# A change to a kernel

A Trainium2 kernel in Tile for eight cores. Each change is traced through the code before it is run; then its result is given, and at the end why.

## The inputs

From the reference program:

~~~python
kernel_name = 'mk_prb_d2_jaxref_r4_36f51a'
~~~

The reference program's inputs, by name, type and shape, before any split over the cores:

~~~text
L0_attn_x: bfloat16 [1, 2048, 512]
L0_attn_wq: bfloat16 [512, 512]
L0_attn_wk: bfloat16 [512, 128]
L0_attn_wv: bfloat16 [512, 128]
L0_attn_wo: bfloat16 [512, 512]
L0_ffn_W_up: bfloat16 [2048, 512]
L0_ffn_W_gate: bfloat16 [2048, 512]
L0_ffn_W_down: bfloat16 [512, 2048]
L1_attn_Wq: bfloat16 [512, 512]
L1_attn_bq: bfloat16 [512]
L1_attn_Wk: bfloat16 [512, 512]
L1_attn_bk: bfloat16 [512]
L1_attn_Wv: bfloat16 [512, 512]
L1_attn_bv: bfloat16 [512]
L1_attn_Wg: bfloat16 [512, 512]
L1_attn_bg: bfloat16 [512]
L1_ffn_Wa: bfloat16 [512, 1536]
L1_ffn_Wp: bfloat16 [512, 512]
L1_ffn_w_std: bfloat16 [16]
L1_ffn_w_rec: bfloat16 [16]
~~~

## The kernel

This version passes the check below. Parts that the changes do not touch are left out, as marked.

~~~python
import math
import ml_dtypes
import numpy as np
import concourse.bass as bass
from concourse import mybir
from concourse.kernels.custom_comms.mesh import (
    tile_mesh_allgather_device,
    tile_mesh_alltoall_device,
)
F32 = mybir.dt.float32
BF = mybir.dt.bfloat16
FH = mybir.dt.float16
# ... lines 13 to 16 left out
GROUPS = [list(range(8))]
# ... lines 18 to 37 left out
def bc(ap, axis, n):
    a = ap.unsqueeze(axis)
    shape = list(a.shape)
    shape[axis] = n
    return a.to_broadcast(shape)
def kernel(tc, ins, outs):
    nc = tc.nc
    out = outs[0]
    x = ins["L0_attn_x"]
    V, S, P, T = nc.vector, nc.scalar, nc.gpsimd, nc.tensor
    eye = np.eye(128, dtype=np.float32)
    idx = np.arange(128)
    upper = (idx[:, None] <= idx[None, :]).astype(np.float32)
    freq = 10000.0 ** (-(np.arange(8, dtype=np.float32) * (2.0 / 16)))
    phase = np.arange(2048, dtype=np.float32)[:, None] * freq[None, :]
    low = np.concatenate([np.arange(64), np.arange(64)])
    mS, mT = np.where(upper.T > 0, 0.0, -1e30), np.where(upper > 0, 0.0, -1e30)
    c_bf = nc.inline_tensor(
        np.concatenate([eye[low], eye[low + 64], mS[low], mS[low + 64], mT[low], mT[low + 64], mS, mT,
                        np.ones((128, 128)), (idx[:, None] == 0) * np.ones((128, 128)), upper], 1).astype(ml_dtypes.bfloat16), name="c_bf")
    c_id = nc.inline_tensor(eye.astype(ml_dtypes.bfloat16), name="c_id")
    c_fh = nc.inline_tensor(eye.astype(np.float16), name="c_fh")
    rope_t = np.repeat(np.stack([np.cos(phase), np.sin(phase)], 1).astype(np.float32), 2, axis=2)
    rope_t = rope_t.reshape(16, 128, 32).transpose(1, 0, 2).reshape(128, 512)
    c_f32 = nc.inline_tensor(
        np.ascontiguousarray(np.concatenate([upper, np.ones((128, 128)), eye, rope_t], 1).astype(np.float32)), name="c_f32")
    from contextlib import ExitStack
    with ExitStack() as es:
        pool = lambda name, bufs: es.enter_context(tc.tile_pool(name=name, bufs=bufs))
        cp = pool("const", 1)
# ... lines 68 to 75 stand in the diff
        def mm():
            return pmm.tile([128, 512], F32, name="mm")
        def mmh(dt):
            return pmm.tile([128, 4, 128], dt, name="mm")
        cid = cp.tile([128, 128], BF, name="cid")
        cfh = cp.tile([128, 128], FH, name="cfh")
        cbf = cp.tile([128, 1408], BF, name="cbf")
# ... lines 83 to 116 stand in the diff
        nc.sync.dma_start(out=cfh[:], in_=c_fh[:, :])
        idb = cid[:]
        h_e0, h_e1, h_s0, h_s1, h_t0, h_t1, maskS, maskST, onesb, e0, m01 = (cbf[:, i * 128:(i + 1) * 128] for i in range(11))
        idh = cfh[:]
        tri, ones32, id32 = (cf[:, i * 128:(i + 1) * 128] for i in range(3))
        ropet = cf[:, 384:896].rearrange("p (t c f) -> p t c f", t=16, c=2)
        wl = [cp.tile([128, 512], BF, name=f"wl{i}") for i in range(2)]
        for i, nm in enumerate("qkvg"):
            nc.sync.dma_start(out=wl[i // 2][64 * (i % 2):64 * (i % 2) + 64, :], in_=ins["L1_attn_W" + nm][:, :])
        brow = cp.tile([128, 256], BF, name="brow")
        wa = ins["L1_ffn_Wa"].rearrange("(k p) n -> p k n", p=128)
        was = cp.tile([128, 4, 192], BF, name="was")
        for o, w, base_ in ((0, 48, 0), (48, 48, 384), (96, 64, 768), (160, 16, 1280), (176, 16, 1408)):
            nc.sync.dma_start(out=was[:, :, o:o + w], in_=wa[:, :, bass.ds(pid * w + base_, w)])
        wsr = cp.tile([128, 2, 2], BF, name="wsr")
        nc.sync.dma_start(out=wsr[:, 0, :], in_=ins["L1_ffn_w_std"][:].partition_broadcast(128))
        nc.sync.dma_start(out=wsr[:, 1, :], in_=ins["L1_ffn_w_rec"][:].partition_broadcast(128))
        wo = cp.tile([128, 4, 512], BF, name="wo")
        nc.sync.dma_start(out=wo[:], in_=ins["L0_attn_wo"].rearrange("(k p) n -> p k n", p=128))
        wp = cp.tile([128, 4, 512], BF, name="wp")
        nc.sync.dma_start(out=wp[:], in_=ins["L1_ffn_Wp"].rearrange("(k p) n -> p k n", p=128))
        qT0 = [None] * 4
        qT1 = [None] * 4
        kT0 = [cp.tile([128, 512], BF, name=f"kT0_{c}") for c in range(4)]
        v0 = [cp.tile([128, 4, 17], FH, name=f"v0_{c}") for c in range(4)]
        kT1 = [cp.tile([128, 2, 512], BF, name=f"kT1_{c}") for c in range(4)]
        v1 = [cp.tile([128, 4, 2, 33], FH, name=f"v1_{c}") for c in range(4)]
        den = cp.tile([128, 4, 2, 4, 2], F32, name="den")
# ... lines 145 to 151 stand in the diff
            P.memset(ka0[c][:], 0.0)
            P.memset(ka0[c][:, :, :, 48:49], 1.0)
            if c == 0:
                zer = cp.tile([128, 256], FH, name="zer")
                P.memset(zer[:], 0.0)
                for c_ in range(4):
                    P.memset(v0[c_][:, :, 16:17], 1.0)
        def late_memsets():
# ... lines 160 to 167 stand in the diff
                P.memset(v1[c][:, :, :, 32:33], 1.0)
            for pc in (1, 2):
                z = 4 - slot(pc + 1)
                P.memset(osnd[pc][:, z:z + 4, :], 0.0)
                P.memset(snds[pc][:, z:z + 4, :], 0.0)
        I32 = mybir.dt.int32
        def ln_stats(src, nm, rs):
            n = len(src)
            st = p2.tile([128, 4, 6], F32, name="bnst")
            mv = p2.tile([128, 4, 2], F32, name="bnmv")
            for t in range(n):
                V.bn_stats(out=st[:, t, :], in_=src[t])
                V.bn_aggr(out=mv[:, t, :], in_=st[:, t, :])
            V.tensor_scalar(nm, mv[:, :n, 0], -1.0, None, ALU.mult)
            ve = p2.tile([128, 4], F32, name="ve")
            V.tensor_scalar(ve[:, :n], mv[:, :n, 1], EPS, None, ALU.add)
            yi = p2.tile([128, 4], I32, name="yi")
            yj = p2.tile([128, 4], I32, name="yj")
            V.tensor_single_scalar(yi[:, :n], ve[:, :n].bitcast(I32), 1, ALU.logical_shift_right)
            V.tensor_scalar(yj[:, :n], yi[:, :n], -1.0, float(0x5F3759DF), ALU.mult, ALU.add)
            y = yj[:, :n].bitcast(F32)
            ta = p2.tile([128, 4], F32, name="ta")
            yb = p2.tile([128, 4], F32, name="yb")
            for dst in (yb[:, :n], rs):
                V.tensor_tensor(ta[:, :n], y, y, ALU.mult)
                V.scalar_tensor_tensor(ta[:, :n], ta[:, :n], -0.5, ve[:, :n], ALU.mult, ALU.mult)
                V.scalar_tensor_tensor(dst, ta[:, :n], 1.5, y, ALU.add, ALU.mult)
# ... lines 195 to 198 left out
        def own_stats():
            ln_stats([xo[:, i, :] for i in range(2)], ost[:, 0:2], ost[:, 2:4])
            tile_mesh_allgather_device(tc, allst[:], ost[:], "R p f -> S p R f", replica_groups=GROUPS, stream="s")
# ... lines 202 to 208 left out
        def shift0(ch, sq, rs, qa):
            ns = p2.tile([128, 4, 5], F32, name="ns0")
            V.tensor_reduce(ns[:], sq[:].rearrange("p t (h d) -> p t h d", h=5), AX.X, ALU.add)
            r2 = p2.tile([128, 4], F32, name="r20")
            V.tensor_tensor(r2[:], rs, rs, ALU.mult)
            V.tensor_tensor(ns[:], ns[:], bc(r2[:], 2, 5), ALU.mult)
            km = p2.tile([128, 1], F32, name="km0")
# ... lines 216 to 218 left out
            kx = cp.tile([1, 1], F32, name=f"kx{ch}")
            V.reduce_max(kx[:], ps[0:1, 0:128], axis=AX.X)
            if ch:
                V.tensor_tensor(kx[:], kx[:], kmax[ch - 1][:], ALU.max)
            kmax[ch] = kx
            ps = mm()
            T.matmul(ps[:, 0:1], lhsT=ones32[0:1, :], rhs=kx[:], start=True, stop=True)
            kb = p2.tile([128, 1], F32, name="kb0")
            V.tensor_copy(kb[:], ps[:, 0:1])
            b2 = p2.tile([128, 4, 4], F32, name="b20")
            V.tensor_scalar(b2[:], ns[:, :, 0:4], kb[:, 0:1], None, ALU.mult)
            bi = p2.tile([128, 4, 4], I32, name="bi0")
            V.tensor_single_scalar(bi[:], b2[:].bitcast(I32), 1, ALU.logical_shift_right)
            bj = p2.tile([128, 4, 4], I32, name="bj0")
            V.tensor_scalar(bj[:], bi[:], float(0x1FBB4F2E), None, ALU.add)
            bb = bj[:].bitcast(F32)
            c1 = p2.tile([128, 4, 4], F32, name="c10")
# ... lines 236 to 242 stand in the diff
                if not mode["exact"]:
                    ln_stats([xc[:, t, :] for t in range(4)], nm, rs)
                    col_sums()
            else:
# ... lines 247 to 253 stand in the diff
                    T.transpose(ps[:, k, :], xc[:, t, k * 128:(k + 1) * 128], idb)
                (S.copy if first else V.tensor_copy)(xT[:, :, t * 128:(t + 1) * 128], ps[:])
            ps = mm()
            for t in range(4):
                for k in range(4):
                    T.matmul(ps[:, t * 96:(t + 1) * 96], lhsT=xT[:, k, t * 128:(t + 1) * 128], rhs=wqkv[:, k, :], start=k == 0, stop=k == 3)
            qkv = p2.tile([128, 4, 96], F32, name="qkv")
            for t in range(4):
                V.scalar_tensor_tensor(qkv[:, t, :], csum[:], nm[:, t:t + 1], ps[:, t * 96:(t + 1) * 96], ALU.mult, ALU.add)
            qk = qkv[:, :, 0:80]
            sq = p1.tile([128, 4, 80], F32, name="sq0")
            if not mode["exact"]:
                if first:
                    S.activation(sq[:], qk, ACT.Square)
                else:
                    P.tensor_tensor(sq[:], qk, qk, ALU.mult)
            E = V
            rt = p2.tile([128, 4, 2, 16], F32, name="ropers")
            E.tensor_tensor(rt[:].rearrange("p t c f -> p t (c f)"), ropet[:, ch * 4:ch * 4 + 4].rearrange("p t c f -> p t (c f)"), bc(rs, 2, 32), ALU.mult)
            q5 = qk.rearrange("p t (h d) -> p t h d", h=5)
            t1 = p1.tile([128, 4, 80], F32, name="ropec")
            t2 = p1.tile([128, 4, 80], F32, name="ropes")
            V.tensor_tensor(t1[:].rearrange("p t (h d) -> p t h d", h=5), q5, bc(rt[:, :, 0, :], 2, 5), ALU.mult)
            E.tensor_tensor(t2[:].rearrange("p t (h d) -> p t h d", h=5), q5, bc(rt[:, :, 1, :], 2, 5), ALU.mult)
            rot = p2.tile([128, 4, 80], F32, name="rot")
            rv, c_, s_ = (a[:].rearrange("p t (f c) -> p t f c", c=2) for a in (rot, t1, t2))
            V.tensor_tensor(rv[:, :, :, 0], c_[:, :, :, 0], s_[:, :, :, 1], ALU.subtract)
            V.tensor_tensor(rv[:, :, :, 1], c_[:, :, :, 1], s_[:, :, :, 0], ALU.add)
            qa, ka = qa0[ch], ka0[ch]
            q4 = rot[:, :, 0:64].rearrange("p t (h d) -> p t h d", h=4)
            k4 = rot[:, :, 64:80]
            V.tensor_copy(ka[:, :, 0, 0:16], k4)
            V.tensor_tensor(ka[:, :, 0, 32:48], k4, ka[:, :, 0, 0:16], ALU.subtract)
            E.tensor_copy(ka[:, :, 0, 16:32], ka[:, :, 0, 0:16])
            V.tensor_copy(ka[:, :, 1, 0:48], ka[:, :, 0, 0:48])
            V.tensor_copy(qa[:, :, :, 0:16], q4)
            V.tensor_copy(qa[:, :, :, 32:48], qa[:, :, :, 0:16])
            V.tensor_tensor(qa[:, :, :, 16:32], q4, qa[:, :, :, 0:16], ALU.subtract)
            if mode["exact"]:
                V.memset(qa[:, :, :, 48:49], 0.0)
            else:
                shift0(ch, sq, rs, qa)
                if first:
                    V.memset(qa[:, 0, :, 48:49], 0.0)
            E.tensor_tensor(v0[ch][:, :, 0:16], qkv[:, :, 80:96], bc(rs, 2, 16), ALU.mult)
            for pr in range(2):
                ps = mmh(BF)
                for t in range(4):
                    T.transpose(ps[:, t, :], qa[:, t, 2 * pr:2 * pr + 2, :].rearrange("p h c -> p (h c)"), idb)
                (S.copy if first else V.tensor_copy)(qT0[ch][:, pr, :], ps[:].rearrange("p t r -> p (t r)"))
            ps = mmh(BF)
            for t in range(4):
                T.transpose(ps[:, t, :], ka[:, t].rearrange("p h c -> p (h c)"), idb)
            (S.copy if first else V.tensor_copy)(kT0[ch][:], ps[:].rearrange("p t r -> p (t r)"))
        def first_rows():
            qa = qa0[0]
            for r in range(2):
                rr = slice(r * 64, r * 64 + 64)
                ps = mm()
                for pr in range(2):
                    o = ps[:, pr * 128:pr * 128 + 128]
                    T.matmul(o, lhsT=qT0[0][rr, pr, 0:128], rhs=kT0[0][rr, 0:128], start=True, stop=False)
                    T.matmul(o, lhsT=h_e0[rr, :], rhs=h_s0[rr, :], start=False, stop=False)
                    T.matmul(o, lhsT=h_e1[rr, :], rhs=h_s1[rr, :], start=False, stop=True)
                qd = qa[:, 0].rearrange("p (a r) c -> p a r c", r=2)
                V.tensor_reduce(qd[:, :, r, 48:49], ps[:, 0:256].rearrange("p (a k) -> p a k", a=2), AX.X, ALU.max, negate=True)
            ps = mmh(BF)
# ... lines 321 to 326 stand in the diff
            else:
                heads, qT, kT, vv, qa, vw = 1, qT1, kT1, v1, qa1, 33
            rows = 128 // heads
            mcol = 48 if layer == 0 else 96
            nk = 4 * b + 4
            def kT_ap(r, c):
                return kT[c][r * rows:(r + 1) * rows, :] if layer == 0 else kT[c][:, slab, :]
            if not exact:
                qm = qT[b][:, slab, :]
            else:
                for ti in range(4):
                    for r in range(heads):
                        mp = p4.tile([128, 5], F32, name="mp")
                        n = 0
                        for c in range(b + 1):
                            w = 512 if c < b else 128 * (ti + 1)
                            ps = mm()
                            T.matmul(ps[:, :w], lhsT=qT[b][r * rows:(r + 1) * rows, slab, ti * 128:(ti + 1) * 128], rhs=kT_ap(r, c)[:, :w],
                                     start=True, stop=c < b)
                            if c == b and layer == 1:
                                T.matmul(ps[:, w - 128:w], lhsT=idb, rhs=maskS, start=False, stop=True)
                            if c == b and layer == 0:
                                rr = slice(r * 64, r * 64 + 64)
                                T.matmul(ps[:, w - 128:w], lhsT=h_e0[rr, :], rhs=h_s0[rr, :], start=False, stop=False)
                                T.matmul(ps[:, w - 128:w], lhsT=h_e1[rr, :], rhs=h_s1[rr, :], start=False, stop=True)
                            V.reduce_max(mp[:, n:n + 1], ps[:, :w], axis=AX.X)
# ... lines 353 to 358 stand in the diff
                    T.transpose(ps[:, t, :], src, idb)
                qmt = p2.tile([128, 512], BF, name="qm")
                V.tensor_copy(qmt[:], ps[:].rearrange("p t r -> p (t r)"))
                qm = qmt[:]
            pv = ppv.tile([128, 4, heads, vw], F32, name="pv")
# ... lines 364 to 369 left out
            if layer == 0:
                order = list(range(nk)) if exact or b else [1, 2, 3, 0]
                for j in order:
                    d = j - 4 * b
                    pe_mask = exact or j == 0
# ... lines 375 to 381 stand in the diff
                            T.matmul(st[:, r, c0:c0 + 128], lhsT=h_e0[rr, :], rhs=h_t0[rr, :], start=False, stop=False)
                            T.matmul(st[:, r, c0:c0 + 128], lhsT=h_e1[rr, :], rhs=h_t1[rr, :], start=False, stop=True)
                    p_ = pt_pool.tile([128, 2, 512], FH if exact else BF, name="pt")
                    S.activation(p_[:, :, c0:], st[:, :, c0:], ACT.Exp, scale=0.25)
                    if d >= 0 and not pe_mask:
# ... lines 387 to 392 stand in the diff
                    p_ = pt_pool.tile([128, 2, 512], FH, name="pt")
                    for jj in range(2):
# ... lines 395 to 401 stand in the diff
                    if j0 < 4 * b:
# ... lines 403 to 408 stand in the diff
                V.tensor_scalar(rec[:], pv[:, :, :, vw - 1:vw], 1e-30, None, ALU.max)
                V.reciprocal(rec[:], rec[:])
            else:
                V.reciprocal(rec[:], pv[:, :, :, vw - 1:vw])
            V.tensor_tensor(dst, pv[:, :, :, 0:vw - 1], rec[:].to_broadcast([128, 4, heads, vw - 1]), ALU.mult)
        ffn = {}
        PIECE = (0, 0, 1, 2)
        F8 = mybir.dt.float8e4
        def slot(ch):
# ... lines 418 to 424 stand in the diff
            V.memset(sums[:], 0.0)
            for i in range(3):
                junk = p2.tile([128, 1024], BF, name="tmp2k")
                S.activation(junk[:], wraw[:, i * 1024:(i + 1) * 1024], ACT.Abs, accum_out=sums[:, i:i + 1])
            tile_mesh_allgather_device(tc, allsums[:], sums[:], "R p f -> S p R f", replica_groups=GROUPS, stream="s")
        def ffn_weights():
            ps = mm()
            T.matmul(ps[:, 0:32], lhsT=ones32, rhs=allsums[:].rearrange("p r f -> p (r f)"), start=True, stop=True)
            sc = cp.tile([128, 4], F32, name="fsc")
            V.tensor_reduce(sc[:], ps[:, 0:32].rearrange("p (r f) -> p f r", r=8), AX.X, ALU.add)
            V.tensor_scalar(sc[:], sc[:], 1.0 / (2048 * 512), 1e-8, ALU.mult, ALU.add)
            th = cp.tile([128, 2, 4], F32, name="fth")
            V.tensor_scalar(th[:, 0, :], sc[:], 0.5, None, ALU.mult)
            V.tensor_scalar(th[:, 1, :], sc[:], -0.5, None, ALU.mult)
            osc = cp.tile([128, 1], F32, name="osc")
            V.tensor_tensor(osc[:], sc[:, 0:1], sc[:, 1:2], ALU.mult)
            V.tensor_tensor(osc[:], osc[:], sc[:, 2:3], ALU.mult)
            V.tensor_scalar(osc[:], osc[:], 0.5, None, ALU.mult)
            ffn["osc"] = osc
            ffn["hup"] = th[:, 0, 0:1]
            for i in range(3):
                neg = p2.tile([128, 1024], BF, name="tmp2k")
                q = cp.tile([128, 1024], BF, name=f"x1_{i}")
                wf = wraw[:, i * 1024:(i + 1) * 1024]
# ... lines 449 to 467 stand in the diff
                V.tensor_scalar(xn[:], xo[:, i, :], ost[:, i:i + 1], ost[:, 2 + i:3 + i], ALU.add, ALU.mult)
                ps = mmh(FH)
# ... lines 470 to 496 stand in the diff
        def prep1():
            for i in range(2):
                ps = mmh(BF)
                for k in range(4):
# ... lines 501 to 526 stand in the diff
            of = o_rcv[:].rearrange("p r c -> p (r c)")
            for k in range(4):
                T.transpose(ps[:, k, :], of[:, k * 128:(k + 1) * 128], idh)
            oT = p2.tile([128, 4, 128], FH, name="oT")
            V.tensor_copy(oT[:], ps[:])
            acc = mm()
            for k in range(4):
                T.matmul(acc[:], lhsT=oT[:, k, :], rhs=wo[:, k, :], start=k == 0, stop=k == 3)
            x1[pc] = cp.tile([128, 512], F32, name=f"x1_{pc}")
            V.tensor_tensor(x1[pc][:], base[:, 1 if pc else 0, :], acc[:], ALU.add)
            st = p2.tile([128, 2], F32, name="midst")
            ln_stats([x1[pc][:]], st[:, 0:1], st[:, 1:2])
            xn = p2.tile([128, 512], FH, name="xn")
            V.tensor_scalar(xn[:], x1[pc][:], st[:, 0:1], st[:, 1:2], ALU.add, ALU.mult)
            ps = mmh(FH)
            for k in range(4):
# ... lines 543 to 557 stand in the diff
                for k in range(4):
                    T.matmul(ps[:, 0:448], lhsT=every[:, R, k * 128:(k + 1) * 128], rhs=w1[:, k, :], start=k == 0, stop=False)
                T.matmul(ps[:, 0:256], lhsT=e0, rhs=brow[:], start=False, stop=True)
                (V.tensor_copy if ch < 2 else S.copy)(pr[:, t, :], ps[:, 0:448])
# ... lines 562 to 568 stand in the diff
            for t in range(4):
                first = kv_state["n"] == 0
                T.matmul(cum[:, t * 64:(t + 1) * 64], lhsT=tri, rhs=kv[:, t, :], start=True, stop=first)
# ... lines 572 to 594 stand in the diff
                    ps = mmh(BF)
                    for t in range(4):
                        T.transpose(ps[:, t, :], src[:, t, h, :], idb)
                    (V.tensor_copy if ch < 2 else S.copy)(dst[:, h, :], ps[:].rearrange("p t r -> p (t r)"))
        def tail(pc, rcv):
            ps = mmh(FH)
            for k in range(4):
                T.transpose(ps[:, k, :], rcv[:, 1, 2 * k:2 * k + 2, :].rearrange("p r c -> p (r c)"), idh)
            yT = p2.tile([128, 4, 128], FH, name="oT")
            V.tensor_copy(yT[:], ps[:])
            acc = mm()
# ... lines 606 to 616 stand in the diff
        orcv = [None] * 3
        snds = [cp.tile([128, 8, 128], FH, name=f"snd{pc}") for pc in range(3)]
        rcvs = [None] * 3
# ... lines 620 to 637 stand in the diff
            dall = cp.tile([128, 8], F32, name="dall")
            tile_mesh_allgather_device(tc, dall[:], dmin[:], "R p f -> S p (R f)", replica_groups=GROUPS, stream="s")
            V.tensor_reduce(dmin[:], dall[:], AX.X, ALU.min)
            ps = mm()
# ... lines 642 to 646 left out
            V.tensor_copy(fl[:], dfl[:, 1:2])
            return nc.values_load(fl[0:1, 0:1], min_val=0, max_val=1)
        def run(exact):
            mode["exact"] = exact
# ... lines 651 to 695 stand in the diff
            run(True)
~~~

## The check

Each version is built for the chip and then run in the instruction-level simulator with its race detector on. The run must end, and the outputs must be finite and agree with the reference within bounds. A version can fail by a data race, a semaphore race, a deadlock, NaN or inf, wrong values, a read of memory that it has not written, or a refusal by the build. The simulator fills memory that was never written with NaN and refuses most reads of bytes that still belong to an earlier tile. Tile gives a tile its slot at its first write; tiles of one tag take their slots in the order in which the code first writes them, while other ready work may be reordered; a deadlock over slots is found when the kernel is built.

## Change 1, to the kernel above

~~~diff
--- before.py
+++ after.py
@@ -68,8 +68,8 @@
         p1 = pool("work1", 1)
         p2 = pool("work2", 2)
         p4 = pool("work4", 4)
-        p8 = pool("big", 5)
-        pt_pool = pool("pt", 7)
+        p16 = pool("big", 3)
+        pt_pool = pool("pt", 6)
         pst = es.enter_context(tc.psum_pool(name="pst", bufs=2))
         pmm = es.enter_context(tc.psum_pool(name="pmm", bufs=3))
         ppv = es.enter_context(tc.psum_pool(name="ppv", bufs=1))
@@ -83,34 +83,34 @@
         cf = cp.tile([128, 896], F32, name="cf")
         wqkv = cp.tile([128, 4, 96], BF, name="wqkv")
         xs = {}
-        def load_x(c2, halves):
-            t = p8.tile([128, 8, 512], BF, name="big8")
-            xr = x[0, c2 * 1024:(c2 + 1) * 1024, :].rearrange("(t p) d -> p t d", p=128)
-            for h in range(halves):
-                w = 8 // halves
-                nc.sync.dma_start(out=t[:, w * h:w * h + w], in_=xr[:, w * h:w * h + w])
-            xs[c2] = t
+        def big(shape, dt):
+            t = p16.tile([128, 8192], dt, name="big16")
+            n = int(np.prod(shape))
+            v = t[:, 0:n]
+            names = "abc"[:len(shape)]
+            return v.rearrange("p (" + " ".join(names) + ") -> p " + " ".join(names), **dict(zip(names, shape)))
+        def load_x(parts):
+            if 0 in parts:
+                xs[0] = big((16, 512), BF)
+            for a, b in ((0, 2), (2, 4), (4, 8), (8, 12), (12, 16)):
+                if a in parts:
+                    nc.sync.dma_start(out=xs[0][:, a:b], in_=x[0, a * 128:b * 128, :].rearrange("(t p) d -> p t d", p=128))
         S.dma_start(out=cid[:], in_=c_id[:, :])
         S.dma_start(out=wqkv[:, :, 0:64], in_=ins["L0_attn_wq"].rearrange("(k p) n -> p k n", p=128))
         S.dma_start(out=wqkv[:, :, 64:80], in_=ins["L0_attn_wk"].rearrange("(k p) n -> p k n", p=128))
         S.dma_start(out=wqkv[:, :, 80:96], in_=ins["L0_attn_wv"].rearrange("(k p) n -> p k n", p=128))
-        xs0 = p8.tile([128, 8, 512], BF, name="big8")
-        xs[0] = xs0
-        xr = x[0, 0:1024, :].rearrange("(t p) d -> p t d", p=128)
-        for h in range(2):
-            nc.sync.dma_start(out=xs0[:, 2 * h:2 * h + 2], in_=xr[:, 2 * h:2 * h + 2])
+        load_x((0, 2))
         nc.sync.dma_start(out=cbf[:], in_=c_bf[:, :])
         S.dma_start(out=cf[:], in_=c_f32[:, :])
         pid = nc.sync.partition_id()
         xo = cp.tile([128, 2, 512], BF, name="xo")
         for i in range(2):
             nc.sync.dma_start(out=xo[:, i, :], in_=x[0, bass.ds(pid * 128 + 1024 * i, 128), :])
-        wraw = p8.tile([128, 3072], BF, name="big8")
+        wraw = cp.tile([128, 3072], BF, name="wraw")
         wup = wraw[:, 0:1024].rearrange("p (a b) -> p a b", a=2)
         wgt = wraw[:, 1024:2048].rearrange("p (a b) -> p a b", a=2)
         wdn = wraw[:, 2048:3072].rearrange("p (a b) -> p a b", a=4)
-        nc.sync.dma_start(out=xs0[:, 4:8], in_=xr[:, 4:8])
-        load_x(1, 2)
+        load_x((4, 8, 12))
         nc.sync.dma_start(out=wup, in_=ins["L0_ffn_W_up"].rearrange("(e p) d -> p e d", p=128))
         nc.sync.dma_start(out=wgt, in_=ins["L0_ffn_W_gate"].rearrange("(e p) d -> p e d", p=128))
         nc.sync.dma_start(out=wdn, in_=ins["L0_ffn_W_down"].rearrange("(k p) e -> p k e", p=128))
@@ -145,7 +145,7 @@
         mode = {"exact": False}
         qa0 = [cp.tile([128, 4, 4, 64], BF, name=f"qa0_{c}") for c in range(2)] * 2
         ka0 = [cp.tile([128, 4, 2, 64], BF, name=f"ka0_{c}") for c in range(2)] * 2
-        qa1 = [cp.tile([128, 4, 2, 128], BF, name=f"qa1_{c}") for c in range(2)] * 2
+        qa1 = [cp.tile([128, 4, 2, 128], BF, name=f"qa1_{c}") for c in range(4)]
         ka1 = [cp.tile([128, 4, 2, 128], BF, name=f"ka1_{c}") for c in range(2)] * 2
         for c in range(2):
             P.memset(qa0[c][:], 0.0)
@@ -160,8 +160,9 @@
             P.memset(brow[:], 0.0)
             for i, nm in enumerate("qkvg"):
                 nc.sync.dma_start(out=brow[0:1, 64 * i:64 * i + 64], in_=ins["L1_attn_b" + nm][:].unsqueeze(0))
+            for c in range(4):
+                V.memset(qa1[c][:], 0.0)
             for c in range(2):
-                P.memset(qa1[c][:], 0.0)
                 P.memset(ka1[c][:], 0.0)
                 P.memset(ka1[c][:, :, :, 96:97], 1.0)
             for c in range(4):
@@ -236,7 +237,7 @@
             V.tensor_scalar(c1[:], bb, -1.04, 320.0, ALU.mult, ALU.add)
             V.scalar_tensor_tensor(qa[:, :, :, 48], bb, -0.2, c1[:], ALU.mult, ALU.min)
         def front0(ch):
-            xc = xs[ch // 2][:, 4 * (ch % 2):4 * (ch % 2) + 4, :]
+            xc = xs[0][:, 4 * ch:4 * ch + 4, :]
             first = ch == 0
             if first:
                 nm, rs = st0[:, 0:4], st0[:, 4:8]
@@ -247,7 +248,7 @@
                 s0, hi = (4 * ch) % 8, ch // 2
                 nm, rs = allst[:, s0:s0 + 4, hi], allst[:, s0:s0 + 4, 2 + hi]
             qT0[ch] = cp.tile([128, 2, 512], BF, name=f"qT_{ch}")
-            xT = p2.tile([128, 4, 512], BF, name="xT")
+            xT = p1.tile([128, 4, 512], BF, name="xT")
             for t in range(4):
                 ps = mmh(BF)
                 for k in range(4):
@@ -321,6 +322,7 @@
             for pr in range(2):
                 T.transpose(ps[:, pr, :], qa[:, 0, 2 * pr:2 * pr + 2, :].rearrange("p h c -> p (h c)"), idb)
             V.tensor_copy(qT0[0][:, :, 0:128], ps[:, 0:2, :])
+        anchor = {}
         def attn(layer, b, slab, dst, exact=True):
             if layer == 0:
                 heads, qT, kT, vv, qa, vw = 2, qT0, kT0, v0, qa0, 17
@@ -353,6 +355,7 @@
                             n += 1
                         qs = qa[b][:, ti, 2 * slab + r, :] if layer == 0 else qa[b][:, ti, slab, :]
                         V.tensor_reduce(qs[:, mcol:mcol + 1], mp[:, :n], AX.X, ALU.max, negate=True)
+                    yield
                 ps = mmh(BF)
                 for t in range(4):
                     src = qa[b][:, t, 2 * slab:2 * slab + 2, :].rearrange("p h c -> p (h c)") if layer == 0 else qa[b][:, t, slab, :]
@@ -375,7 +378,7 @@
                     c0 = 128 * d if d > 0 else 0
                     st = pst.tile([128, 2, 512], F32, name="st")
                     for r in range(2):
-                        T.matmul(st[:, r, c0:], lhsT=kT_ap(r, j // 4)[:, (j % 4) * 128:(j % 4) * 128 + 128], rhs=qm[r * 64:(r + 1) * 64, c0:], start=True, stop=d < 0 or not pe_mask)
+                        anchor["pe"] = T.matmul(st[:, r, c0:], lhsT=kT_ap(r, j // 4)[:, (j % 4) * 128:(j % 4) * 128 + 128], rhs=qm[r * 64:(r + 1) * 64, c0:], start=True, stop=d < 0 or not pe_mask)
                     if d >= 0 and pe_mask:
                         for r in range(2):
                             rr = slice(r * 64, r * 64 + 64)
@@ -387,6 +390,7 @@
                         V.tensor_tensor(p_[:, :, c0:c0 + 128], p_[:, :, c0:c0 + 128], bc(m01, 1, 2), ALU.mult)
                     for r in range(2):
                         pv_add(j, r, p_[:, r, :], order)
+                    yield
             else:
                 for j0 in range(0, nk, 2):
                     st = pst.tile([128, 2, 512], F32, name="st")
@@ -395,7 +399,7 @@
                         j = j0 + jj
                         d = j - 4 * b
                         c0 = 128 * d if d > 0 else 0
-                        T.matmul(st[:, jj, c0:], lhsT=kT_ap(0, j // 4)[:, (j % 4) * 128:(j % 4) * 128 + 128], rhs=qm[:, c0:], start=True, stop=d < 0)
+                        anchor["pe"] = T.matmul(st[:, jj, c0:], lhsT=kT_ap(0, j // 4)[:, (j % 4) * 128:(j % 4) * 128 + 128], rhs=qm[:, c0:], start=True, stop=d < 0)
                         if d >= 0:
                             T.matmul(st[:, jj, c0:c0 + 128], lhsT=idb, rhs=maskST, start=False, stop=True)
                             S.activation(p_[:, jj, c0:], st[:, jj, c0:], ACT.Exp)
@@ -403,6 +407,7 @@
                         S.activation(p_[:], st[:], ACT.Exp)
                     for jj in range(2):
                         pv_add(j0 + jj, 0, p_[:, jj, :], list(range(nk)))
+                    yield
             rec = p2.tile([128, 4, heads, 1], F32, name=f"rec{layer}")
             if not exact:
                 V.tensor_copy(den[:, b, slab].unsqueeze(3), pv[:, :, :, vw - 1:vw])
@@ -418,7 +423,6 @@
             return (0, 4, 0, 4)[ch]
         allsums = cp.tile([128, 8, 4], F32, name="fsums")
         wq8 = {}
-        wm = cp.tile([128, 6, 512], BF, name="wm")
         base = cp.tile([128, 2, 512], F32, name="base")
         def ffn_sums():
             sums = cp.tile([128, 4], F32, name="fsum")
@@ -449,19 +453,27 @@
                 V.tensor_scalar(neg[:], wf, th[:, 1, i:i + 1], None, ALU.is_lt)
                 V.scalar_tensor_tensor(q[:], wf, th[:, 0, i:i + 1], neg[:], ALU.is_gt, ALU.subtract)
                 ffn[i] = q
-            n = 0
-            for i, e in ((0, 0), (1, 0), (0, 1), (1, 1), (2, 0), (2, 1)):
-                ps = mmh(BF)
-                for k in range(4):
-                    c = e * 512 + k * 128 if i < 2 else k * 256 + e * 128
-                    T.transpose(ps[:, k, :], ffn[i][:, c:c + 128], idb)
-                m_ = wm[:, n, :]
-                n += 1
-                V.tensor_copy(m_, ps[:].rearrange("p k c -> p (k c)"))
-                w8 = p8.tile([128, 8, 512], BF, name="big8")
-                tile_mesh_allgather_device(tc, w8[:], m_, "R p f -> S p R f", replica_groups=GROUPS, stream="w")
-                wq8[i, e] = w8
-        def ffn_rows():
+            wm = cp.tile([128, 3, 1024], BF, name="wraw")
+            for i in range(3):
+                for e in range(2):
+                    ps = mmh(BF)
+                    for k in range(4):
+                        c = e * 512 + k * 128 if i < 2 else k * 256 + e * 128
+                        T.transpose(ps[:, k, :], ffn[i][:, c:c + 128], idb)
+                    V.tensor_copy(wm[:, i, e * 512:(e + 1) * 512], ps[:].rearrange("p k c -> p (k c)"))
+            for i in range(2):
+                wq8[i] = big((8, 1024), BF)
+            ffn["wm"] = wm
+            with tc.collective(replica_groups=GROUPS, shared_outs=[wq8[0], wq8[1]], sems=1, stream="w") as cc:
+                (recv,) = cc.sems
+                inc = 0
+                for i in range(2):
+                    inc += cc.remote_dma_broadcast_einops(wq8[i], wm[:, i, :], remote_sem=recv, repeat="R p f -> S p R f")
+                cc.wait_inc(recv, inc, acquire=[wq8[0], wq8[1]])
+        def ffn_send_down():
+            wq8[2] = big((8, 1024), BF)
+            tile_mesh_allgather_device(tc, wq8[2], ffn["wm"][:, 2, :], "R p f -> S p R f", replica_groups=GROUPS, stream="w")
+        def ffn_up():
             xnT = cp.tile([128, 4, 256], FH, name="xnT")
             for i in range(2):
                 xn = p2.tile([128, 512], FH, name="xn")
@@ -470,27 +482,30 @@
                 for k in range(4):
                     T.transpose(ps[:, k, :], xn[:, k * 128:(k + 1) * 128], idh)
                 V.tensor_copy(xnT[:, :, i * 128:(i + 1) * 128], ps[:])
-            hid = cp.tile([128, 2, 8, 256], BF, name="hid")
+            hid = p1.tile([128, 4096], BF, name="pr1")[:].rearrange("p (e r c) -> p e r c", e=2, r=8)
+            ffn["hid"] = hid
             for e in range(2):
                 for R in range(0, 8, 2):
                     up = mm()
                     for r in range(2):
                         for k in range(4):
-                            T.matmul(up[:, r * 256:(r + 1) * 256], lhsT=wq8[0, e][:, R + r, k * 128:(k + 1) * 128], rhs=xnT[:, k, :], start=k == 0, stop=k == 3)
+                            T.matmul(up[:, r * 256:(r + 1) * 256], lhsT=wq8[0][:, R + r, e * 512 + k * 128:e * 512 + (k + 1) * 128], rhs=xnT[:, k, :], start=k == 0, stop=k == 3)
                     th = p1.tile([128, 512], F32, name="ftanh")
                     S.activation(th[:], up[:], ACT.Tanh, scale=ffn["hup"])
-                    sl = p2.tile([128, 512], F32, name="fsl")
+                    sl = p2.tile([128, 512], F32, name="tmp2k")
                     V.scalar_tensor_tensor(sl[:], th[:], 1.0, up[:], ALU.add, ALU.mult)
                     gt = mm()
                     for r in range(2):
                         for k in range(4):
-                            T.matmul(gt[:, r * 256:(r + 1) * 256], lhsT=wq8[1, e][:, R + r, k * 128:(k + 1) * 128], rhs=xnT[:, k, :], start=k == 0, stop=k == 3)
+                            T.matmul(gt[:, r * 256:(r + 1) * 256], lhsT=wq8[1][:, R + r, e * 512 + k * 128:e * 512 + (k + 1) * 128], rhs=xnT[:, k, :], start=k == 0, stop=k == 3)
                     V.tensor_tensor(hid[:, e, R:R + 2].rearrange("p e r -> p (e r)"), sl[:], gt[:], ALU.mult)
+                    yield
+        def ffn_down():
             for i in range(2):
                 dn = mm()
                 for e in range(2):
                     for R in range(8):
-                        T.matmul(dn[:], lhsT=hid[:, e, R, i * 128:(i + 1) * 128], rhs=wq8[2, e][:, R, :], start=R + e == 0, stop=R + e == 8)
+                        T.matmul(dn[:], lhsT=ffn["hid"][:, e, R, i * 128:(i + 1) * 128], rhs=wq8[2][:, R, e * 512:(e + 1) * 512], start=R + e == 0, stop=R + e == 8)
                 V.scalar_tensor_tensor(base[:, i, :], dn[:], ffn["osc"][:, 0:1], xo[:, i, :], ALU.mult, ALU.add)
         w1 = cp.tile([128, 4, 448], BF, name="w1")
         cs1 = cp.tile([128, 2, 32], F32, name="cs1")
@@ -501,26 +516,26 @@
                     T.transpose(ps[:, k, :], wl[i][:, k * 128:(k + 1) * 128], idb)
                 V.tensor_copy(w1[:, :, i * 128:(i + 1) * 128], ps[:])
             ra = cp.tile([128, 2, 2], F32, name="ra")
-            P.tensor_scalar(ra[:, 0, :], wsr[:, 1, :], 0.1, None, ALU.is_gt)
-            P.tensor_scalar(ra[:, 1, :], ra[:, 0, :], -1.0, 1.0, ALU.mult, ALU.add)
+            V.tensor_scalar(ra[:, 0, :], wsr[:, 1, :], 0.1, None, ALU.is_gt)
+            V.tensor_scalar(ra[:, 1, :], ra[:, 0, :], -1.0, 1.0, ALU.mult, ALU.add)
             sq = cp.tile([128, 2, 2], F32, name="sq1")
-            P.tensor_scalar(sq[:], wsr[:], 1e-8, None, ALU.max)
+            V.tensor_scalar(sq[:], wsr[:], 1e-8, None, ALU.max)
             for h in range(2):
                 ql = was[:, :, 160 + 8 * h:168 + 8 * h]
                 kl = was[:, :, 176 + 8 * h:184 + 8 * h]
-                P.tensor_copy(w1[:, :, 256 + 32 * h:280 + 32 * h], was[:, :, 24 * h:24 * h + 24])
-                P.tensor_copy(w1[:, :, 320 + 32 * h:344 + 32 * h], was[:, :, 48 + 24 * h:72 + 24 * h])
+                V.tensor_copy(w1[:, :, 256 + 32 * h:280 + 32 * h], was[:, :, 24 * h:24 * h + 24])
+                V.tensor_copy(w1[:, :, 320 + 32 * h:344 + 32 * h], was[:, :, 48 + 24 * h:72 + 24 * h])
                 t = p1.tile([128, 4, 4, 8], F32, name="seltmp")
-                P.tensor_scalar(t[:, 0], kl, ra[:, 0, h:h + 1], None, ALU.mult)
-                P.tensor_scalar(t[:, 1], ql, ra[:, 1, h:h + 1], None, ALU.mult)
-                P.tensor_scalar(t[:, 2], ql, ra[:, 0, h:h + 1], None, ALU.mult)
-                P.tensor_scalar(t[:, 3], kl, ra[:, 1, h:h + 1], None, ALU.mult)
-                P.tensor_tensor(w1[:, :, 280 + 32 * h:288 + 32 * h], t[:, 0], t[:, 1], ALU.add)
-                P.tensor_tensor(w1[:, :, 344 + 32 * h:352 + 32 * h], t[:, 2], t[:, 3], ALU.add)
+                V.tensor_scalar(t[:, 0], kl, ra[:, 0, h:h + 1], None, ALU.mult)
+                V.tensor_scalar(t[:, 1], ql, ra[:, 1, h:h + 1], None, ALU.mult)
+                V.tensor_scalar(t[:, 2], ql, ra[:, 0, h:h + 1], None, ALU.mult)
+                V.tensor_scalar(t[:, 3], kl, ra[:, 1, h:h + 1], None, ALU.mult)
+                V.tensor_tensor(w1[:, :, 280 + 32 * h:288 + 32 * h], t[:, 0], t[:, 1], ALU.add)
+                V.tensor_tensor(w1[:, :, 344 + 32 * h:352 + 32 * h], t[:, 2], t[:, 3], ALU.add)
                 isq = 1.0 / math.sqrt(32.0)
                 for (o, a, w) in ((0, 0, 24), (24, 1, 8)):
-                    P.tensor_scalar(cs1[:, h, o:o + w], sq[:, a, h:h + 1].to_broadcast([128, w]), isq, None, ALU.mult)
-            P.tensor_copy(w1[:, :, 384:448], was[:, :, 96:160])
+                    V.tensor_scalar(cs1[:, h, o:o + w], sq[:, a, h:h + 1].to_broadcast([128, w]), isq, None, ALU.mult)
+            V.tensor_copy(w1[:, :, 384:448], was[:, :, 96:160])
         x1 = {}
         def mid(pc, o_rcv):
             ps = mmh(FH)
@@ -543,15 +558,15 @@
                 T.transpose(ps[:, k, :], xn[:, k * 128:(k + 1) * 128], idh)
             mine = p2.tile([128, 512], FH, name="xn1mine")
             V.tensor_copy(mine[:], ps[:].rearrange("p k r -> p (k r)"))
-            every = p8.tile([128, 8, 512], FH, name="big8")
-            tile_mesh_allgather_device(tc, every[:], mine[:], "R p f -> S p R f", replica_groups=GROUPS, stream="a")
+            every = big((8, 512), FH)
+            tile_mesh_allgather_device(tc, every, mine[:], "R p f -> S p R f", replica_groups=GROUPS, stream="a")
             return every
         kvacc = cp.tile([128, 64], F32, name="kvacc")
         kv_state = {"n": 0}
         def front1(ch, every):
             snd = snds[PIECE[ch]]
             qT1[ch] = cp.tile([128, 2, 512], BF, name=f"qT_{ch}")
-            pr = p8.tile([128, 4, 448], F32, name="big8")
+            pr = p1.tile([128, 2048], F32, name="pr1")[:, 0:1792].rearrange("p (t c) -> p t c", t=4)
             for t in range(4):
                 R = slot(ch) + t
                 ps = mm()
@@ -562,7 +577,7 @@
             th = p2.tile([128, 4, 64], F32, name="gth")
             S.activation(th[:], pr[:, :, 192:256], ACT.Tanh, scale=0.5)
             kv = p2.tile([128, 4, 64], F32, name="kv")
-            P.tensor_tensor(kv[:], pr[:, :, 64:128], pr[:, :, 128:192], ALU.mult)
+            V.tensor_tensor(kv[:], pr[:, :, 64:128], pr[:, :, 128:192], ALU.mult)
             u = p2.tile([128, 4, 64], F32, name="gu")
             V.scalar_tensor_tensor(u[:], th[:], 1.0, pr[:, :, 0:64], ALU.add, ALU.mult)
             cum = mm()
@@ -572,23 +587,24 @@
                 if not first:
                     T.matmul(cum[:, t * 64:(t + 1) * 64], lhsT=ones32, rhs=kvacc[:], start=False, stop=True)
                 if first:
-                    P.tensor_copy(kvacc[:], kv[:, t, :])
+                    V.tensor_copy(kvacc[:], kv[:, t, :])
                 else:
-                    P.tensor_tensor(kvacc[:], kvacc[:], kv[:, t, :], ALU.add)
+                    V.tensor_tensor(kvacc[:], kvacc[:], kv[:, t, :], ALU.add)
                 kv_state["n"] += 1
             s0 = slot(ch)
             V.scalar_tensor_tensor(snd[:, s0:s0 + 4, 0:64], cum[:, 0:256].rearrange("p (t c) -> p t c", t=4), 0.5, u[:], ALU.mult, ALU.mult)
-            P.tensor_copy(v1[ch][:, :, :, 0:32], pr[:, :, 384:448].rearrange("p t (h d) -> p t h d", h=2))
+            V.tensor_copy(v1[ch][:, :, :, 0:32], pr[:, :, 384:448].rearrange("p t (h d) -> p t h d", h=2))
             qs = p2.tile([128, 4, 2, 32], F32, name="qs1")
             V.tensor_tensor(qs[:], pr[:, :, 256:320].rearrange("p t (h d) -> p t h d", h=2), bc(cs1[:], 1, 4), ALU.mult)
             qa, ka = qa1[ch], ka1[ch]
             q, k = qs[:], pr[:, :, 320:384].rearrange("p t (h d) -> p t h d", h=2)
-            V.memset(qa[:, :, :, 96:97], 0.0)
+            if mode["exact"]:
+                V.memset(qa[:, :, :, 96:97], 0.0)
             V.tensor_copy(qa[:, :, :, 0:32], q)
-            P.tensor_copy(qa[:, :, :, 64:96], qa[:, :, :, 0:32])
+            V.tensor_copy(qa[:, :, :, 64:96], qa[:, :, :, 0:32])
             V.tensor_tensor(qa[:, :, :, 32:64], q, qa[:, :, :, 0:32], ALU.subtract)
             V.tensor_copy(ka[:, :, :, 0:32], k)
-            P.tensor_copy(ka[:, :, :, 32:64], ka[:, :, :, 0:32])
+            V.tensor_copy(ka[:, :, :, 32:64], ka[:, :, :, 0:32])
             V.tensor_tensor(ka[:, :, :, 64:96], k, ka[:, :, :, 0:32], ALU.subtract)
             for src, dst in ((qa, qT1[ch]), (ka, kT1[ch])):
                 for h in range(2):
@@ -606,11 +622,11 @@
             for k in range(4):
                 T.matmul(acc[:], lhsT=yT[:, k, :], rhs=wp[:, k, :], start=k == 0, stop=k == 3)
             res = p2.tile([128, 8, 64], F32, name="tmp2k")
-            P.tensor_tensor(res[:], x1[pc][:].rearrange("p (r c) -> p r c", r=8), rcv[:, 0], ALU.add)
+            V.tensor_tensor(res[:], x1[pc][:].rearrange("p (r c) -> p r c", r=8), rcv[:, 0], ALU.add)
             fo = p2.tile([128, 512], BF, name="xn1mine")
             V.tensor_tensor(fo[:], res[:].rearrange("p r c -> p (r c)"), acc[:], ALU.add)
-            fin = p8.tile([128, 8, 512], BF, name="big8")
-            tile_mesh_allgather_device(tc, fin[:], fo[:], "R p f -> S p R f", replica_groups=GROUPS, stream="a")
+            fin = big((8, 512), BF)
+            tile_mesh_allgather_device(tc, fin, fo[:], "R p f -> S p R f", replica_groups=GROUPS, stream="a")
             r0, n, s0 = ((0, 8, 0), (1024, 4, 0), (1536, 4, 4))[pc]
             nc.sync.dma_start(out=out[0, r0:r0 + 128 * n, :].rearrange("(r p) d -> p r d", p=128), in_=fin[:, s0:s0 + n, :])
         osnd = [cp.tile([128, 8, 64], FH, name=f"osnd{pc}") for pc in range(3)]
@@ -620,18 +636,23 @@
         def l0_attn(ch):
             s0 = slot(ch)
             for pr in range(2):
-                attn(0, ch, pr, osnd[PIECE[ch]][:, s0:s0 + 4, 32 * pr:32 * pr + 32].rearrange("p t (h d) -> p t h d", h=2), exact=mode["exact"])
+                yield from attn(0, ch, pr, osnd[PIECE[ch]][:, s0:s0 + 4, 32 * pr:32 * pr + 32].rearrange("p t (h d) -> p t h d", h=2), exact=mode["exact"])
         def l0_exchange(pc):
             orcv[pc] = p2.tile([128, 8, 64], FH, name="orcv")
             tile_mesh_alltoall_device(tc, orcv[pc][:], osnd[pc][:], replica_groups=GROUPS, stream="a")
         def l1_attn(ch):
             s0 = slot(ch)
             for h in range(2):
-                attn(1, ch, h, snds[PIECE[ch]][:, s0:s0 + 4, 64 + 32 * h:96 + 32 * h].unsqueeze(2))
+                yield from attn(1, ch, h, snds[PIECE[ch]][:, s0:s0 + 4, 64 + 32 * h:96 + 32 * h].unsqueeze(2))
         def l1_out(pc):
             rcvs[pc] = p2.tile([128, 2, 8, 64], FH, name="rcv")
             tile_mesh_alltoall_device(tc, rcvs[pc][:], snds[pc][:], "R p S (a c) -> S p a R c", sizes={"a": 2}, replica_groups=GROUPS, stream="a")
-            tail(pc, rcvs[pc])
+        def adv(g, n=1000):
+            for _ in range(n):
+                if next(g, g) is g:
+                    break
+        def behind():
+            return tc.issue_after(anchor["pe"].ins)
         def flag_of():
             dmin = cp.tile([128, 1], F32, name="dmin")
             V.tensor_reduce(dmin[:], den[:].rearrange("p a b c d -> p (a b c d)"), AX.X, ALU.min)
@@ -651,45 +672,79 @@
             kv_state["n"] = 0
             fast = not exact
             if exact:
-                load_x(0, 2)
-                load_x(1, 2)
+                load_x((0, 2, 4, 8, 12))
             front0(0)
             if fast:
                 first_rows()
                 own_stats()
                 late_memsets()
-            l0_attn(0)
+            a0, a1, a2, a3 = (l0_attn(c) for c in range(4))
+            b0, b1, b2, b3 = (l1_attn(c) for c in range(4))
+            adv(a0)
+            front0(1)
             if fast:
                 ffn_sums()
-            front0(1)
+            adv(a1, 2)
+            front0(2)
             if fast:
-                ffn_weights()
-            front0(2)
-            l0_attn(1)
+                with behind():
+                    ffn_weights()
+            adv(a1)
             l0_exchange(0)
+            front0(3)
             if fast:
-                ffn_rows()
+                ffn_send_down()
+            adv(a2, 4)
+            if fast:
                 prep1()
-            ev0 = mid(0, orcv[0])
-            front0(3)
-            l0_attn(2)
+                up = ffn_up()
+                for _ in range(8):
+                    adv(a2, 2)
+                    with behind():
+                        adv(up, 1)
+                adv(up)
+            adv(a2)
             l0_exchange(1)
-            front1(0, ev0)
-            front1(1, ev0)
-            ev1 = mid(1, orcv[1])
-            l0_attn(3)
+            adv(a3, 2)
+            if fast:
+                with behind():
+                    ffn_down()
+            adv(a3, 2)
+            with behind():
+                ev0 = mid(0, orcv[0])
+            adv(a3, 4)
+            with behind():
+                ev1 = mid(1, orcv[1])
+            adv(a3, 4)
+            with behind():
+                front1(0, ev0)
+            adv(a3, 6)
+            with behind():
+                front1(1, ev0)
+            adv(a3, 8)
+            with behind():
+                front1(2, ev1)
+            adv(a3)
             l0_exchange(2)
-            l1_attn(0)
-            front1(2, ev1)
-            ev2 = mid(2, orcv[2])
-            l1_attn(1)
+            adv(b0)
+            with behind():
+                ev2 = mid(2, orcv[2])
+            adv(b1)
             l1_out(0)
-            front1(3, ev2)
-            l1_attn(2)
+            adv(b2, 8)
+            with behind():
+                front1(3, ev2)
+            adv(b2)
+            with behind():
+                tail(0, rcvs[0])
             l1_out(1)
             flag = flag_of() if fast else None
-            l1_attn(3)
+            adv(b3, 11)
+            with behind():
+                tail(1, rcvs[1])
+            adv(b3)
             l1_out(2)
+            tail(2, rcvs[2])
             return flag
         flag = run(False)
         with tc.If(flag > 0):
~~~

### Trace

1. Hunks in order.
- Pools: `big8` 5 x 8 KiB becomes `big16` 3 x 16 KiB; `pt` goes from 7 to 6.
- `big()` returns views; `load_x(parts)` fills one x tile. `wraw` moves to `cp`.
- `qa1` becomes four tiles, zeroed on V.
- `front0` slices `xs[0]`; `xT` moves to one buffer.
- `attn` becomes a generator that records `anchor["pe"]`.
- FFN: `wm` takes tag `wraw`; one collective fills `wq8[0]` and `wq8[1]`, a later allgather fills `wq8[2]`; `hid` shares tag `pr1` with `pr`; `sl` uses `tmp2k`.
- `prep1`, `front1` and `tail` move work from P to V.
- `run` is reordered, with `issue_after` blocks.

2. Loads. For `(16, 512)`, n = 8192 and the view is `p (a b) -> p a b`, with 16 x 512 x 2 = 16384 B. `load_x((0, 2))` writes rows 0:2 and 2:4; `load_x((4, 8, 12))` writes 4:8, 8:12 and 12:16. `front0(0)` reads 0:4 and `front0(3)` reads 12:16, so all 16 are written. The exact run passes all five starts and makes a new tile. For `(8, 512)` the view covers 4096 elements, all written by the eight-way allgather.

3. Do three `big16` slots suffice? First-write order in the fast run is xs, wq8[0], wq8[1], wq8[2], ev0, ev1, ev2, fin0, fin1, fin2.
- xs, wq8[0] and wq8[1] fill all three.
- wq8[2] needs xs gone; its last reader, `front0(3)`, stands just before `ffn_send_down`.
- ev0 and ev1 take the slots of wq8[0] and wq8[1], last read in `ffn_up`, which `adv(up)` finishes earlier.
- ev2 needs wq8[2]'s slot (read in `ffn_down`) or ev0's (last read by `front1(1)`); both precede `mid(2)`.
- fin0 to fin2 follow the last readers of ev0, ev1 and ev2, `front1(3)` included.

Each release depends only on earlier code, so no slot cycle forms.

4. One-buffer tags.
- `wraw`: the raw weights are read by `ffn_sums` and by the `neg`/`q` operations; the first `wm` write follows those loops.
- `pr1`: `hid` is last read in `ffn_down`; the first `pr` is in `front1(0)`, later.
- `x1_{i}`: q is last transposed in `ffn_weights`; `x1[0]` comes in `mid(0)`.
- `qT_{ch}`: qT1[0], [1] and [2] are written while `a3` is paused, but `a3` reads only `qT0[3]`; qT1[3] comes after `adv(a3)`.

Each reuse is a wait on earlier work.

5. Two-buffer tags. orcv0 and orcv1 are both live before `mid(0)`, which makes two; orcv2 comes after both mids. rcv0 is read in `tail(0)` before `l1_out(1)`, and rcv1 before `l1_out(2)`. The counts fit.

6. Aliased q tiles. `qa0[2]` is `qa0[0]`, and exact `attn` still writes and transposes `qa[b]`. `front0(2)` comes after `adv(a0)` has exhausted chunk 0; `front0(3)` comes after `adv(a1)`. Neither overwrites a live chunk. For layer 1, `front1(0)`, `front1(1)` and `front1(2)` all precede `b0`, and layer-1 attention defaults to `exact=True`; four distinct `qa1` tiles serve that. `ka1` is still shared in pairs, but it is read only inside `front1`.

7. Column 96 of `qa1`: the memset is now conditional. In the fast run `late_memsets` zeroes all four tiles before any `front1`; columns 0:96 are then overwritten. Attention sets column 96 after the transpose into `qT1`. In the exact run the memset clears the old maximum. Correct in both.

8. Generator trips. Fast `a2` yields 12 per pair, 24 in all: 4, then 8 x 2 = 16, leaving 4. Fast `a3` yields 32; 2 + 2 + 4 + 4 + 6 + 8 = 26, leaving 6. `up` yields 8 and the last `adv(up)` ends it. `b2` yields 4 + 6 per head; after 8 it sits in head 0, reading keys 0 to 2, so `front1(3)` is not needed yet. `b3` starts after `front1(3)`. In exact mode the counts grow, but `adv` without a count drains each.

9. Can `issue_after` close a loop? The first use follows `a0`, so the anchor exists; in the exact run `a0` resets it before any use. Every anchor is an earlier PE matmul, and edges run from later PE work to it. Collective ready signals are exempt. The anchor depends on nothing inside the block, so there is no cycle.

10. PSUM: `st` 2 x 2 banks, `mm` 3, `pv` 1, total 8. Paused generators keep only `pv`, and no two attentions are open at once. `up` and `gt` need two `mm` slots and neither outlives a yield.

11. FFN values. `wm[:, i, e*512 + k*128]` holds the old `m_` blocks, and the reads use the same offset. `hid` is 2 x 8 x 256 = 4096. `stop` is R + e == 8, true only at (7, 1). `base` is written before `mid(0)`; the exact run reuses it. The joint collective sums both increments into `inc` before its one wait, with both outputs acquired; a full total admits no partial meeting.

12. Engines. Moved V operations read SBUF; `hid` and `base` take one PSUM input each, and the Trainium skill's PSUM page allows a VectorE instruction at most one tensor input from there. `res` has two SBUF inputs. Pointer scalars from `ra` are fp32.

13. Space. Removed: 40 + 14 + 6 (`wm`) + 8 (`hid`) + 4 (`xT`) + 4 (`fsl`) = 76 KiB. Added: 48 + 12 + 6 + 4 (`qa1`) + 8 (`pr1`) = 78 KiB, a growth of 2 KiB. Bytes per partition, rounding small tiles to 32: visible const 96800; work2 17472 x 2 = 34944; work1 18688; work4 128; big 49152; pt 12288; total 212000. The SBUF page gives about 208 KiB usable, about 212,800 B. That leaves about 800 B for `ost`, `allst`, `st0`, `csum` and the flag tiles, allocated in lines left out; at the shapes their uses show they need about 640 B. It fits narrowly, and the exact figure is not fully on the page.

14. Weighing. No printed line leads to a race, cycle, stale read or changed value. The riskiest new access is `wq8[2]` landing in the slot of x; `front0(3)` standing before `ffn_send_down` closes it. The remaining doubt is the thin space margin, with the generator order second. The forecast is a pass.

Verdict before the run: it passes the check (chance of passing: 72 in 100).

### Result

The version passed the check.

## Why change 1 passed

A near version produced NaN or inf:

~~~text
concourse.bass_interp.WorkerFailure: Worker process crashed during simulation: 1 (exit code 1), 2 (exit code 1), 3 (exit code 1), 4 (exit code 1), 5 (exit code 1), 6 (exit code 1), 7 (exit code 1), 8 (exit code 1)
Worker 1 raised bass_rust.NonfiniteError: dt.float32@st_2570_set:[[1024, 128], [1, 512]]_acted has 2 nonfinite elements, 0.0030517578125%
(The other workers' errors are in this exception's `raised`, and on stderr.)
~~~

From that version to this one (the hunks that bear on the fault; 4 others are left out):

~~~diff
--- before.py
+++ after.py
@@ -146,5 +146,5 @@
         qa0 = [cp.tile([128, 4, 4, 64], BF, name=f"qa0_{c}") for c in range(2)] * 2
         ka0 = [cp.tile([128, 4, 2, 64], BF, name=f"ka0_{c}") for c in range(2)] * 2
-        qa1 = [cp.tile([128, 4, 2, 128], BF, name=f"qa1_{c}") for c in range(2)] * 2
+        qa1 = [cp.tile([128, 4, 2, 128], BF, name=f"qa1_{c}") for c in range(4)]
         ka1 = [cp.tile([128, 4, 2, 128], BF, name=f"ka1_{c}") for c in range(2)] * 2
         for c in range(2):
@@ -161,6 +161,7 @@
             for i, nm in enumerate("qkvg"):
                 nc.sync.dma_start(out=brow[0:1, 64 * i:64 * i + 64], in_=ins["L1_attn_b" + nm][:].unsqueeze(0))
+            for c in range(4):
+                V.memset(qa1[c][:], 0.0)
             for c in range(2):
-                P.memset(qa1[c][:], 0.0)
                 P.memset(ka1[c][:], 0.0)
                 P.memset(ka1[c][:, :, :, 96:97], 1.0)
@@ -595,5 +599,6 @@
             qa, ka = qa1[ch], ka1[ch]
             q, k = qs[:], pr[:, :, 320:384].rearrange("p t (h d) -> p t h d", h=2)
-            V.memset(qa[:, :, :, 96:97], 0.0)
+            if mode["exact"]:
+                V.memset(qa[:, :, :, 96:97], 0.0)
             V.tensor_copy(qa[:, :, :, 0:32], q)
             V.tensor_copy(qa[:, :, :, 64:96], qa[:, :, :, 0:32])
~~~

The weakest place is the new order: `run` calls `front1(2, ev1)` before `adv(b0)`. `attn` for layer 1 runs with `exact=True`, so it reads `qa[b]` again: it puts the negated row maximum in column 96, then transposes that tile into `qm`. Chunk 0's q rows must therefore survive in `qa1[0]` until `b0` has run. The line that keeps them is `qa1 = [... for c in range(4)]`; `late_memsets` zeroes all four tiles, which covers the columns `front1` does not write.

In the near version `range(2)] * 2` made `qa1[2]` the same tile as `qa1[0]`. `front1(2)` replaced chunk 0's q with chunk 2's. `b0` then took its maxima from `qT1[0]`, which is chunk 0, but built `qm` from chunk 2's rows. The shift no longer bounded the scores, and Exp overflowed.

The message names `st` over 128 partitions and 512 columns after the activation. That fits the layer-1 diagonal call `st[:, jj, c0:]` with c0 = 0; `b0` as the caller is likely, not named.

Tile keeps the accesses ordered, so this is a fault of values, not a race. The rule comes from the code. In the kernel before the change, `l1_attn(0)` stood before `front1(2, ev1)`, which made two tiles enough.

On a chip. No chip run of this version is shown, and a pass in the simulator leaves that open.

The trace in hindsight. The forecast was right. Step 6 decided it: `front1(0)`, `front1(1)` and `front1(2)` precede `b0`, layer-1 attention re-reads `qa1`, and four tiles serve that. Step 14 ranked `wq8[2]` as the riskiest access, while the near run broke on the `qa1` alias. The recount of step 13 gives the same 96800, 34944, 18688, 128, 49152 and 12288, in total 212000, with about 800 bytes left. That step rested on left-out allocations; the build settles that they fit.

To carry over. When a reorder prepares a later chunk before an earlier chunk's attention has run, check whether that attention still re-reads or writes the prepared tile, and count how many chunks share it through a list repeated with `* 2`.
